# A change to a kernel

A Trainium2 kernel in raw Bass. Each change is traced through the code before it is run; then its result is given, and at the end why.

## The inputs

From the reference program:

~~~python
kernel_name = 'mk_adaln_d1_jaxref_r8_ce9e51'
~~~

The reference program's inputs, by name, type and shape:

~~~text
L0_attn_x: float32 [8, 512, 128]
L0_attn_W_in: float32 [256, 128]
L0_attn_W_state: float32 [128, 128]
L0_attn_W_dt: float32 [128, 128]
L0_attn_b_dt: float32 [128]
L0_attn_A_log: float32 [128]
L0_attn_W_C: float32 [128, 128]
L0_attn_D: float32 [128]
L0_attn_W_out: float32 [128, 128]
L0_ffn_Wq: float32 [128, 128]
L0_ffn_bq: float32 [128]
L0_ffn_Wk: float32 [128, 128]
L0_ffn_bk: float32 [128]
L0_ffn_Wv: float32 [128, 128]
L0_ffn_bv: float32 [128]
L0_ffn_Wo: float32 [128, 128]
L0_ffn_bo: float32 [128]
L0_ffn_Wg: float32 [128, 8]
L0_ffn_bg: float32 [8]
L0_ffn_W1: float32 [8, 128, 512]
L0_ffn_b1: float32 [8, 512]
L0_ffn_W2: float32 [8, 512, 128]
L0_ffn_b2: float32 [8, 128]
L0_ffn_g1: float32 [128]
L0_ffn_be1: float32 [128]
L0_ffn_g2: float32 [128]
L0_ffn_be2: float32 [128]
L0_c: float32 [8, 128]
L0_wmod: float32 [128, 768]
~~~

## The kernel

This version passes the check below. Parts that the changes do not touch are left out, as marked.

~~~python
from contextlib import ExitStack
import concourse.bass as bass
from concourse import mybir
ALU = mybir.AluOpType
ACT = mybir.ActivationFunctionType
AX = mybir.AxisListType
F32 = mybir.dt.float32
F32R = mybir.dt.float32r
I32 = mybir.dt.int32
P = 128
LN_EPS = 1e-5
RATE_EPS = 1e-4
DT_MAX = 10.0
DT_CLAMP = 20.0
MIN_GATE = 0.25
BANK = 512
SMAX_BANKS = 3
PV_AT = 1
STACK_STEP = 2
class Queue:
    def __init__(self, sem):
        self.sem, self.count, self.steps, self.met = sem, 0, [], {}
    def wait(self, *marks):
        for sem, value in marks:
            if self.met.get(sem.name, 0) < value:
                self.met[sem.name] = value
                self.steps.append(lambda e, s=sem, v=value: e.wait_ge(s, v))
    def do(self, instruction, after=(), signal=True):
        self.wait(*after)
        if not signal:
            self.steps.append(instruction)
            return None
        self.count += 1
        self.steps.append(lambda e: instruction(e).then_inc(self.sem, 1))
        return (self.sem, self.count)
    def dma(self, stream, out, in_, after=()):
        self.wait(*after)
        stream.count += 16
        self.steps.append(lambda e: e.dma_start(out, in_).then_inc(stream.sem, 16))
        return (stream.sem, stream.count)
    def play(self, engine):
        for step in self.steps:
            step(engine)
class Stream:
    def __init__(self, sem):
        self.sem, self.count = sem, 0
class Slot:
    def __init__(self, ap):
        self.ap, self.marks, self.held = ap, (), False
    @property
    def free(self):
        return self.marks
    @free.setter
    def free(self, marks):
        self.marks, self.held = tuple(marks), False
class Ring:
    def __init__(self, slots):
        self.slots, self.n = slots, 0
    def ready(self):
        return not all(slot.held for slot in self.slots)
    def take(self):
        assert self.ready(), "all slots taken"
        while self.slots[self.n % len(self.slots)].held:
            self.n += 1
        slot = self.slots[self.n % len(self.slots)]
        self.n += 1
        slot.held = True
        return slot
    def get(self):
        while not self.ready():
            yield
        return self.take()
class Region:
    def __init__(self, nc, start):
        self.nc, self.at = nc, start
    def place(self, name, shape, dtype=F32):
        size = 4
        for n in shape[1:]:
            size *= n
        start = (self.at + 31) // 32 * 32
        self.at = start + size
        assert self.at <= self.nc.sbuf_usable_end, (name, self.at)
        return self.nc.alloc_sbuf_tensor_at(name, shape, dtype, offset=start)
def pause(steps):
    for _ in range(steps):
        yield
def chained(parts):
    for part in parts:
        yield from part
def run_beside(parts, at_once):
    running, parts = [], list(parts)
    while parts or running:
        if parts and len(running) < at_once:
            running.append(parts.pop(0))
        for part in list(running):
            if next(part, "ended") == "ended":
                running.remove(part)
def adaln_block(nc, a, out):
    B, L, D = a["x"].shape
    TB = L // P
    NT = B * TB
    H = 16
    HD = D // H
    G4 = 4
    E, _, FF = a["W1"].shape
    NF = FF // P
    K = 2
    SCORE_SCALE = float(HD) ** -0.5
    DEEP = 4
    LEAD = 24
    NUMBERS = 8
    GROUPS = ((0, B - 2), (B - 2, B))
    assert D == P and L == BANK and H == G4 * G4 and 3 * HD < 32
    tiles_of = [(K * L * (hi - lo) + E * (P - 1)) // P for lo, hi in GROUPS]
    x_tiles = a["x"].rearrange("b (i p) d -> b p i d", p=P)
    out_tiles = out.rearrange("b (i p) d -> b p i d", p=P)
    sorted_x = [nc.dram_tensor(f"sorted_x{n}", [t * P, D], F32).ap() for n, t in enumerate(tiles_of)]
    sorted_y = [nc.dram_tensor(f"sorted_y{n}", [t * P, D], F32).ap() for n, t in enumerate(tiles_of)]
    with ExitStack() as scope:
        sem = lambda name: scope.enter_context(nc.semaphore(name))
        pe, act, dve, pool, sp = (Queue(sem(n)) for n in ("pe_done", "act_done", "dve_done", "pool_done", "sp_done"))
        stream = lambda name: Stream(sem(name))
        s_first, s_ssm, s_consts = stream("first_in"), stream("ssm_weights_in"), stream("consts_in")
        s_zero, s_moe = stream("zeroed"), stream("moe_weights_in")
        s_ones = stream("ones_row_in")
        s_x = [stream(f"x_in_{b}") for b in range(B)]
        s_stack = [stream(f"stack_in_{n}") for n in range(2)]
        s_max = [stream(f"max_in_{n}") for n in range(4)]
        s_scatter = [stream(f"scattered_{n}") for n in range(2)]
        s_load = [stream(f"sorted_x_in_{n}") for n in range(4)]
        s_store = [stream(f"sorted_y_out_{n}") for n in range(4)]
        s_gather = [stream(f"gathered_{n}") for n in range(2)]
        s_out = [stream(f"out_stored_{n}") for n in range(2)]
        psum = scope.enter_context(nc.psum_tensor("psum", [P, 8, BANK], F32))
        banks = [Slot(psum[:, n, :]) for n in range(8)]
        keep = Region(nc, nc.sbuf_base)
        X = keep.place("X", [P, NT, D])
        ident = keep.place("ident", [P, P])
        rows = keep.place("rows", [P, B, 4, D])
        SB, CB, GG, GBE = range(4)
        vec_names = ["b_dt", "A_log", "Dskip", "bq", "bq_rot", "bk", "bk_rot", "bv"]
        vecs = keep.place("vecs_sb", [P, len(vec_names)])
        row_names = ["bo", "g1", "be1", "g2", "be2"]
        row_pack = keep.place("row_pack_sb", [P, len(row_names) * D + 2 * E])
        rowc = row_pack[:, 0:len(row_names) * D].rearrange("p (n d) -> p n d", d=D)
        bg_row = row_pack[:, len(row_names) * D:len(row_names) * D + E]
        pri_row = row_pack[:, len(row_names) * D + E:len(row_names) * D + 2 * E]
        W_Q, W_QR, W_K, W_KR, W_V, W_O = range(6)
        widths = [6 * D, L, L, P, E, E * NF]
        consts = keep.place("consts_sb", [P, sum(widths)])
        Wqkv, cos_t, sin_t, before, Wg, b1c = (consts[:, sum(widths[:n]):sum(widths[:n + 1])] for n in range(len(widths)))
# ... lines 152 to 167 left out
        QS, KS = [None, None], [None, None]
        KS[0] = keep.place("KS0", [P, G4, L], F32R)
        experts_at = keep.at
        QS[0] = keep.place("QS0", [P, H, L], F32R)
        late_at = keep.at
        KS[1] = keep.place("KS1", [P, G4, L], F32R)
        QS[1] = keep.place("QS1", [P, H, L], F32R)
        rest_at = keep.at
        ssm = Region(nc, rest_at)
        gate = ssm.place("gate", [P, B, L])
        Wssm = ssm.place("Wssm", [P, 6, D])
        W_INU, W_GATE, W_STATE, W_DT, W_C, W_OUT = range(6)
# ... lines 180 to 182 left out
        setup = Region(nc, ssm.at)
        ssm_work = [{n: ssm.place(f"{n}_{i}", [P, L]) for n in ("dt", "ed")} for i in range(DEEP)]
        first_pack = setup.place("first_pack_sb", [P, B + 6 * D])
        cT, wmod = first_pack[:, 0:B], first_pack[:, B:B + 6 * D].rearrange("c (n d) -> c n d", n=6)
        silu_c = setup.place("silu_c", [P, B])
        silu_cb = setup.place("silu_cb", [P, B, P])
        bv_b = setup.place("bv_b", [P, P])
        gates = setup.place("gates", [P, 2, B, D])
        gsign = setup.place("gsign", [P, 2, B, D])
        stats_a = setup.place("stats_a", [P, DEEP, TB, 6])
        mv_a = setup.place("mv_a", [P, DEEP, TB, 2])
        rstd_a = setup.place("rstd_a", [P, DEEP, TB])
        xn_a = setup.place("xn_a", [P, DEEP, TB, D])
        early_at = ssm.at
        early = Region(nc, early_at)
        vaug0 = early.place("vaug0", [P, TB, H, 32])
        h2T_slot = Slot(early.place("h2T", [P, L]))
        rope = [early.place(f"rope{i}", [P, L]) for i in range(2)]
        hi = early.place("hi", [P, L], F32R)
        lo = early.place("lo", [P, L], F32R)
        stats_b = early.place("stats_b", [P, 2, TB, 6])
        mv_b = early.place("mv_b", [P, 2, TB, 2])
        rstd_b = early.place("rstd_b", [P, 2, TB])
        constrow = early.place("constrow", [G4 * TB, 2, P])
        col = lambda name: vecs[:, vec_names.index(name):vec_names.index(name) + 1]
        row = lambda name: rowc[:, row_names.index(name), :]
        over_tiles = lambda ap: ap.unsqueeze(1).to_broadcast([P, TB, D])
        tiles = lambda t, b: t[:, b * TB:(b + 1) * TB, :]
        flat = lambda ap: ap.rearrange("p i d -> p (i d)")
        sp.dma(s_first, first_pack[:, :], a["first_pack"])
        first_in = act.dma(s_first, ident[:, :], a["ident"])
        x_in = [sp.dma(s_x[0], tiles(X, 0), x_tiles[0])]
        sp.dma(s_ssm, Wssm[:, :, :], a["ssm_pack"].rearrange("c (n d) -> c n d", d=D))
        sp.dma(s_ssm, vecs[:, :], a["vecs"])
        ssm_in = sp.dma(s_ssm, row_pack[:, :], a["row_pack"].partition_broadcast(P))
        x_in += [sp.dma(s_x[b], tiles(X, b), x_tiles[b]) for b in range(1, B)]
        sp.dma(s_consts, consts[:, :], a["consts"])
        consts_in = sp.dma(s_consts, tile_no[:, :], a["tile_no"][:, 0:max(tiles_of)])
        half_set = dve.do(lambda e: e.memset(half[:, :], -0.5))
        ones_set = dve.do(lambda e: e.memset(ones[:, :], 1.0))
        cleared = [{}, {}]
        def clear_stacks(i):
            for t in (QS[i], KS[i]):
                for j in range(0, t.shape[1], 4):
                    cleared[i] = pool.do(lambda e, t=t, j=j: e.memset(t[:, j:j + 4, :].bitcast(F32), 0.0))
                    yield
        for _ in clear_stacks(0):
            pass
        for n, t in enumerate(tiles_of):
            zeroed = sp.dma(s_zero, sorted_x[n].rearrange("(p r) d -> p (r d)", p=P),
                            QS[0][:, :, :].bitcast(F32).rearrange("p h t -> p (h t)")[:, 0:t * D], [cleared[0]])
        def chain(queue):
            last = [()]
            def step(instruction, after=()):
                mark = queue.do(instruction, [*last[0], *after])
                last[0] = (mark,)
                return mark
            return step
        def normalise(src, dst, stats, mv, rstd, after, free):
            for i in range(TB):
                seen = dve.do(lambda e, i=i: e.bn_stats(stats[:, i, :], src[:, i, :]), [*after, *free])
            for i in range(TB):
                summed = dve.do(lambda e, i=i: e.bn_aggr(mv[:, i, :], stats[:, i, :]), [seen])
            with_eps = pool.do(lambda e: e.tensor_scalar(rstd[:, :], mv[:, :, 1], LN_EPS, None, ALU.add), [summed])
            powered = pool.do(lambda e: e.tensor_tensor(rstd[:, :], rstd[:, :], half[:, :], ALU.pow), [with_eps, half_set])
            yield
            yield
            yield
            for i in range(TB):
                done = dve.do(lambda e, i=i: e.tensor_scalar(
                    dst[:, i, :], src[:, i, :], mv[:, i, 0:1], rstd[:, i:i + 1], ALU.subtract, ALU.mult), [powered])
            return done
        def transpose_tiles(src, bank, after):
            for i in range(TB):
                done = pe.do(lambda e, i=i: e.transpose(bank.ap[:, i * P:(i + 1) * P], src(i), ident[:, :]),
                             [*after, *bank.free], signal=i == TB - 1)
            return done
        def per_tile_product(bank, lhsT, rhs, after, width=D):
            for i in range(TB):
                done = pe.do(lambda e, i=i: e.matmul(bank.ap[:, i * width:(i + 1) * width], lhsT(i), rhs, start=True, stop=True),
                             [*after, *bank.free], signal=i == TB - 1)
            return done
# ... lines 265 to 267 left out
        mod_sa = dve.do(lambda e: e.tensor_copy(modc[:, 0, :], banks[0].ap[:, 0:B]), [mods])
        mod_ready = dve.do(lambda e: e.tensor_scalar(modc[:, 1, :], banks[0].ap[:, B:2 * B], 1.0, None, ALU.add), [mods])
        banks[0].free = (mod_sa, mod_ready)
        made_ready = {}
        def make_rows():
            for b in range(B):
                spread = dve.do(lambda e, b=b: e.tensor_scalar(silu_cb[:, b, :], ones[:, :], silu_c[:, b:b + 1], None, ALU.mult), [silued, ones_set])
            yield
            for b in range(B):
# ... lines 277 to 288 left out
            yield
            m = dve.do(lambda e: e.tensor_scalar(g, g, MIN_GATE, None, ALU.max), [m])
            yield
            m = dve.do(lambda e: e.scalar_tensor_tensor(out=g, in0=sgn, scalar=-1.0, in1=g, op0=ALU.add, op1=ALU.mult), [m])
            gates_ready = m
            yield
            made_ready["cb"] = pool.do(lambda e: e.tensor_scalar(rows[:, :, CB, :], rows[:, :, CB, :], 1.0, 1.0, ALU.add, ALU.mult), [sb_cb])
            over_rows = lambda ap: ap.unsqueeze(1).to_broadcast([P, B, D])
            made_ready["Wout"] = dve.do(lambda e: e.tensor_tensor(Wout_b[:, :, :], gates[:, 0, :, :], over_rows(Wssm[:, W_OUT, :]), ALU.mult), [gates_ready, ssm_in])
            yield
            gg = pool.do(lambda e: e.tensor_tensor(rows[:, :, GG, :], gates[:, 1, :, :], over_rows(row("g2")), ALU.mult), [gates_ready, ssm_in, gb_in])
            made_ready["gg"] = pool.do(lambda e: e.tensor_tensor(rows[:, :, GBE, :], gates[:, 1, :, :], over_rows(row("be2")), ALU.mult), [gg])
            fused_bank = banks[6]
            for n, wi in enumerate((W_STATE, W_DT)):
                fused = pe.do(lambda e, n=n, wi=wi: e.matmul(fused_bank.ap[:, n * D:(n + 1) * D], Wssm[:, W_INU, :], Wssm[:, wi, :], start=True, stop=True), [ssm_in, *fused_bank.free])
            made_ready["fused"] = dve.do(lambda e: e.tensor_copy(Wfused[:, :, :].rearrange("p n d -> p (n d)"), fused_bank.ap[:, 0:2 * D]), [fused])
            fused_bank.free = (made_ready["fused"],)
            m = dve.do(lambda e: e.scalar_tensor_tensor(out=rate3[:, 0:1], in0=col("A_log"), scalar=-1.0, in1=col("A_log"), op0=ALU.mult, op1=ALU.min), [ssm_in])
            made_ready["A"] = dve.do(lambda e: e.tensor_scalar(rate3[:, 1:2], col("A_log"), 0.0, None, ALU.max), [m])
            yield from clear_stacks(1)
            bv_spread = dve.do(lambda e: e.tensor_scalar(bv_b[:, :], ones[:, :], col("bv"), None, ALU.mult), [ssm_in, ones_set])
            row_bank = banks[7]
            bv_wo = pe.do(lambda e: e.matmul(row_bank.ap[:, 0:D], bv_b[:, :], Wqkv[:, W_O, :], start=True, stop=True), [bv_spread, consts_in, *row_bank.free])
            made_ready["attn_row"] = dve.do(lambda e: e.tensor_tensor(attn_row[:, :], row_bank.ap[:, 0:D], row("bo"), ALU.add), [bv_wo])
            row_bank.free = (made_ready["attn_row"],)
            yield
        hT_in, gated, x2_in = {}, {}, {}
        a_free = [() for _ in range(DEEP)]
        turn_banks, gate_banks = Ring(banks[0:3]), Ring(banks[3:6])
        def first_part(b):
            s = b % DEEP
            xn = xn_a[:, s]
            normed = yield from normalise(tiles(X, b), xn, stats_a[:, s], mv_a[:, s], rstd_a[:, s], [x_in[b]], a_free[s])
            yield
            bank = turn_banks.take()
            turned = transpose_tiles(lambda i: xn[:, i, :], bank, [normed, first_in])
            a_free[s] = (turned,)
            yield
# ... lines 327 to 334 left out
            out_bank.free = (gated[b],)
        run_beside([make_rows()] + [first_part(b) for b in range(B)], DEEP + 1)
        first_done = [(q.sem, q.count) for q in (pe, act, dve, pool)]
        act.steps.append(lambda e: e.preload_act_table_set("natural_log_exp_and_others"))
        m = act.do(lambda e: e.activation(rate3[:, 2:3], rate3[:, 0:1], ACT.Exp), [made_ready["A"]])
# ... lines 340 to 343 left out
        for bank in banks:
# ... lines 345 to 347 left out
        ssm_ends = []
        def second_part(b):
            s = b % DEEP
            dt, ed, z = ssm_work[s]["dt"], ssm_work[s]["ed"], gate[:, b, :]
            free = ssm_free[s]
            bank_dt = dt_banks.take()
            p_dt = pe.do(lambda e: e.matmul(bank_dt.ap, Wfused[:, 1, :], hT[:, b, :], start=True, stop=True), [hT_in[b], made_ready["fused"], *bank_dt.free])
            yield
            m = dve.do(lambda e: e.tensor_scalar(dt[:, :], bank_dt.ap, col("b_dt"), DT_CLAMP, ALU.add, ALU.min), [p_dt, *free["dt"]])
            bank_dt.free = (m,)
            yield
            m = act.do(lambda e: e.activation(ed[:, :], dt[:, :], ACT.Exp), [m, *free["ed"]])
            m = act.do(lambda e: e.activation(dt[:, :], ed[:, :], ACT.Ln, bias=1.0), [m])
            yield
            m = pool.do(lambda e: e.tensor_scalar(ed[:, :], dt[:, :], DT_MAX, negrate[:, 0:1], ALU.min, ALU.mult), [m, rate_ready])
            yield
            m = act.do(lambda e: e.activation(ed[:, :], ed[:, :], ACT.Exp), [m])
            bank_b = b_banks.take()
            p_b = pe.do(lambda e: e.matmul(bank_b.ap, Wfused[:, 0, :], hT[:, b, :], start=True, stop=True), [*bank_b.free])
            yield
            m = dve.do(lambda e: e.tensor_scalar(ed[:, :], ed[:, :], 0.0, 1.0, ALU.max, ALU.min), [m])
            m = dve.do(lambda e: e.scalar_tensor_tensor(out=dt[:, :], in0=ed[:, :], scalar=-1.0, in1=bank_b.ap, op0=ALU.add, op1=ALU.mult), [m, p_b])
            bank_b.free = (m,)
            yield
            m = dve.do(lambda e: e.tensor_tensor_scan(dt[:, :], ed[:, :], dt[:, :], 0.0, ALU.mult, ALU.subtract), [m])
            free["ed"] = (m,)
            yield
            bank_y = y_banks.take()
            p_y = pe.do(lambda e: e.matmul(bank_y.ap, Wssm[:, W_C, :], dt[:, :], start=True, stop=True), [m, *bank_y.free])
            free["dt"] = (p_y,)
            yield
            m = dve.do(lambda e: e.tensor_tensor(z, bank_y.ap, z, ALU.mult), [p_y, gated[b]])
            bank_y.free = (m,)
            yield
            m = dve.do(lambda e: e.scalar_tensor_tensor(out=z, in0=hT[:, b, :], scalar=col("Dskip"), in1=z, op0=ALU.mult, op1=ALU.add), [m])
            yield
            bank_o = o_banks.take()
            p_o = per_tile_product(bank_o, lambda i: z[:, i * P:(i + 1) * P], Wout_b[:, b, :], [m, made_ready["Wout"]])
            yield
            x2_in[b] = dve.do(lambda e: e.tensor_tensor(flat(tiles(X, b)), flat(tiles(X, b)), bank_o.ap, ALU.add), [p_o])
            bank_o.free = (x2_in[b],)
            ssm_ends[:] = [x2_in[b], p_o]
        HI1, HI2, LO, MAXROW = 0, HD, 2 * HD, 3 * HD
        VW = 32
        ones_row, zero_row = constrow[:, 1, :], constrow[:, 0, :]
        row_set = [dve.do(lambda e: e.memset(zero_row, 0.0), first_done), dve.do(lambda e: e.memset(ones_row, 1.0), first_done)]
        for i in range(2):
            for g in range(G4):
                r = 32 * g + MAXROW
                ones_in = sp.dma(s_ones, KS[i][r:r + 1, :, :].bitcast(F32), ones_row, [*row_set, cleared[i], zeroed])
        v_ones = pool.do(lambda e: e.memset(vaug0[:, :, :, HD:VW], 0.0), first_done)
        v_ones = pool.do(lambda e: e.memset(vaug0[:, :, :, HD:HD + 1], 1.0), [v_ones])
        v_set = [(v_ones,), None]
        stack_read = [(), ()]
        v_read = [(), ()]
        held = {k: () for k in ("hi", "lo", "max0", "max1", "oT", "ao0", "ao1", "rs", "rope0", "rope1", "small", "slots")}
        ready, sent, x1_in, routed = {}, {}, {}, {}
        collected = [0] * B
        left = set()
        def prepare(b):
            s, hs = b % 2, tiles(X1, b)
            vaug_b = vaug[s] if b else vaug0
            while b not in x2_in:
                yield
            normed = yield from normalise(tiles(X, b), hs, stats_b[:, 0], mv_b[:, 0], rstd_b[:, 0], [x2_in[b], *(ssm_done if b else first_done)], ())
            m = pool.do(lambda e: e.tensor_tensor(hs, hs, over_tiles(rows[:, b, CB, :]), ALU.mult), [normed, made_ready["cb"]])
            yield
            h2_in = pool.do(lambda e: e.tensor_tensor(hs, hs, over_tiles(rows[:, b, SB, :]), ALU.add), [m])
            yield from pause(5)
            bank, slot = (yield from misc.get()), h2T_slot
            turned = transpose_tiles(lambda i: hs[:, i, :], bank, [h2_in])
            h2T = slot.ap
            h2T_in = act.do(lambda e: e.activation(h2T[:, :], bank.ap, ACT.Copy), [turned, *slot.free])
            bank.free = (h2T_in,)
            yield
            yield
            for n, (wp, wr, bp, br) in enumerate(((W_Q, W_QR, "bq", "bq_rot"), (W_K, W_KR, "bk", "bk_rot"))):
                def rope_half(j, w_, bias, table):
                    bank = yield from misc.get()
                    p = pe.do(lambda e: e.matmul(bank.ap, Wqkv[:, w_, :], h2T[:, :], start=True, stop=True), [h2T_in, *bank.free])
                    m = dve.do(lambda e: e.scalar_tensor_tensor(out=rope[j][:, :], in0=bank.ap, scalar=col(bias), in1=table[:, :],
                                                                op0=ALU.add, op1=ALU.mult), [p, *held[f"rope{j}"]])
                    bank.free = (m,)
                    return m
                m1 = yield from rope_half(0, wp, bp, cos_t)
                yield
                yield
                m2 = yield from rope_half(1, wr, br, sin_t)
                yield
                yield
                m3 = pool.do(lambda e: e.tensor_tensor(rope[0][:, :], rope[0][:, :], rope[1][:, :], ALU.add), [m1, m2])
                held["rope1"] = (m3,)
                yield
                yield
                m4 = dve.do(lambda e: e.tensor_copy(hi[:, :], rope[0][:, :]), [m3, *held["hi"]])
                yield
                m5 = pool.do(lambda e: e.tensor_tensor(lo[:, :], rope[0][:, :], hi[:, :].bitcast(F32), ALU.subtract), [m4, *held["lo"]])
                held["rope0"] = (m5,)
                yield
                while b - 2 not in left and b >= 2:
                    yield
                rows_of = ((HI1, hi), (HI2, hi), (LO, lo)) if n == 0 else ((HI1, hi), (LO, hi), (HI2, lo))
                if n == 0:
                    for g in range(G4):
                        r = 32 * g + MAXROW
                        sp.dma(s_stack[s], QS[s][r:r + 1, g * G4:(g + 1) * G4, :].bitcast(F32), zero_row, [*row_set, cleared[s], zeroed, *stack_read[s]])
                        if g % 2:
                            yield
                for r, part in rows_of:
                    for g in range(G4):
                        r0 = 32 * g + r
                        dst = QS[s][r0:r0 + HD, g * G4:(g + 1) * G4, :] if n == 0 else KS[s][r0:r0 + HD, :, :]
                        stacked = sp.dma(s_stack[s], dst.bitcast(F32), part[32 * g:32 * g + 32, :].bitcast(F32),
                                         [m4 if part is hi else m5, cleared[s], zeroed, *stack_read[s]])
                        if g % STACK_STEP == STACK_STEP - 1:
                            yield
                held["hi"] = held["lo"] = (stacked,)
                yield
            v_bank = yield from misc.get()
            p_v = per_tile_product(v_bank, lambda i: h2T[:, i * P:(i + 1) * P], Wqkv[:, W_V, :], [h2T_in])
            slot.free = (p_v,)
            yield
            v_in = act.do(lambda e: e.activation(vaug_b[:, :, :, 0:HD], v_bank.ap.rearrange("p (i h d) -> p i h d", i=TB, h=H), ACT.Copy), [p_v, *v_set[s], *v_read[s]])
            v_bank.free = (v_in,)
            ready[b] = (stacked, v_in, h2_in)
            yield
        run_beside([*(second_part(b) for b in range(DEEP)), prepare(0), *(second_part(b) for b in range(DEEP, B))], DEEP + 1)
        ssm_done = [*ssm_ends, (pool.sem, pool.count), (act.sem, act.count), (dve.sem, dve.count)]
        for bank in banks:
            bank.free = (*bank.free, *ssm_done)
        mid = Region(nc, rest_at)
        vaug = [vaug0, mid.place("vaug1", [P, TB, H, VW])]
        PT = Ring([Slot(mid.place(f"PT{i}", [P, L])) for i in range(8)])
        turned_x = Ring([Slot(mid.place(f"turned_x{i}", [P, L])) for i in range(2)])
        negmax = mid.place("negmax", [P, 2, G4 * TB])
        maxT = mid.place("maxT", [G4 * TB, 2, P], F32R)
        oT = mid.place("oT", [P, L])
        rsum = mid.place("rsum", [P, TB, G4])
        ao = mid.place("ao", [P, 2, TB, D])
        lg = mid.place("lg", [P, TB, E])
        t8 = mid.place("t8", [P, 2, TB, E])
        t1 = mid.place("t1", [P, 6, TB])
        NTG = max(h - l for l, h in GROUPS) * TB
        sorting = mid
        counts = sorting.place("counts", [P, E * NTG])
# ... lines 493 to 496 left out
        compared = sorting.place("compared", [1, max(tiles_of), E])
        tile_expert = sorting.place("tile_expert", [1, max(tiles_of)])
        assert mid.at <= early_at
        smax_banks, score_banks, pv_banks = Ring(banks[0:SMAX_BANKS]), Ring(banks[SMAX_BANKS:5]), Ring(banks[5:6])
        v_ones = pool.do(lambda e: e.memset(vaug[1][:, :, :, HD:VW], 0.0), ssm_done)
        v_ones = pool.do(lambda e: e.memset(vaug[1][:, :, :, HD:HD + 1], 1.0), [v_ones])
        v_set[1] = (v_ones,)
        def maxima():
            pending = []
            for n, (b, g) in enumerate(units):
                s, t = b % 2, n % 2
                while b not in ready:
                    yield
                for G in range(G4):
                    h = g * G4 + G
                    for i in range(TB):
                        bank = smax_banks.take()
                        p_s = pe.do(lambda e, G=G, h=h, i=i, k=bank, s=s: e.matmul(k.ap, QS[s][:, h, i * P:(i + 1) * P], KS[s][:, G, :], start=True, stop=True),
                                    [ready[b][0], ones_in, *bank.free])
                        found = dve.do(lambda e, c=G * TB + i, k=bank, t=t: e.tensor_reduce(negmax[:, t, c:c + 1], k.ap, AX.X, ALU.max, negate=True), [p_s, *held[f"max{t}"]])
                        bank.free = (found,)
                        if pending and G * TB + i >= 1 and (pending[0][0] or misc.ready()):
                            pending.pop(0)[1]()
                        yield
                state = {}
                def turn(t=t, found=found, state=state):
                    bank = state["bank"] = misc.take()
                    state["turned"] = pe.do(lambda e: e.transpose(bank.ap[0:G4 * TB, 0:P], negmax[:, t, :], ident[:, :]), [found, *bank.free])
                    m = dve.do(lambda e: e.tensor_copy(maxT[:, t, :], bank.ap[0:G4 * TB, 0:P]), [state["turned"], *held[f"max{t}"]])
                    bank.free = (m,)
                    state["m"] = m
                def send(n=n, b=b, g=g, s=s, t=t, state=state, last=p_s):
                    r = 32 * g + MAXROW
                    sent[n] = sp.dma(s_max[n % 4], QS[s][r:r + 1, g * G4:(g + 1) * G4, :].bitcast(F32), maxT[:, t, :].bitcast(F32), [state["m"], last])
                    held[f"max{t}"] = (sent[n],)
                pending = [(False, turn), (True, send)]
            while pending:
                if pending[0][0] or misc.ready():
                    pending.pop(0)[1]()
                yield
        def collect(b, g, t_in):
            yield
            yield
            bank = yield from misc.get()
            turned = transpose_tiles(lambda i: oT[:, i * P:(i + 1) * P], bank, [t_in])
            held["oT"] = (turned,)
            o = bank.ap.rearrange("p (i j r) -> p i j r", i=TB, j=G4)
            yield
            m = dve.do(lambda e: e.reciprocal(rsum[:, :, :].unsqueeze(3), o[:, :, :, HD:HD + 1]), [turned, *held["rs"]])
            dst = ao[:, b % 2, :, 32 * g:32 * g + 32].rearrange("p i (j d) -> p i j d", j=G4)
            m = dve.do(lambda e: e.tensor_tensor(dst, o[:, :, :, 0:HD], rsum[:, :, :].unsqueeze(3).to_broadcast([P, TB, G4, HD]), ALU.mult), [m, *held[f"ao{b % 2}"]])
            bank.free = (m,)
            held["rs"] = (m,)
            held["ao_in"] = m
            collected[b] += 1
        def finish(b):
            hs, s = tiles(X1, b), b % 2
            bank, slot = (yield from misc.get()), turned_x.take()
            turned = transpose_tiles(lambda i: ao[:, s, i, :], bank, [held["ao_in"]])
            held[f"ao{s}"] = (turned,)
            m = act.do(lambda e: e.activation(slot.ap[:, :], bank.ap, ACT.Copy), [turned, *slot.free])
            bank.free = (m,)
            added = pool.do(lambda e: e.tensor_tensor(hs, hs, over_tiles(attn_row[:, :]), ALU.add), [ready[b][2], made_ready["attn_row"]])
            yield
            yield
            out_bank = yield from misc.get()
            p_o = per_tile_product(out_bank, lambda i: slot.ap[:, i * P:(i + 1) * P], Wqkv[:, W_O, :], [m])
            slot.free = (p_o,)
# ... lines 565 to 567 left out
            yield
            dst = tiles(X1, b)
            normed = yield from normalise(hs, dst, stats_b[:, 1], mv_b[:, 1], rstd_b[:, 1], [m], ())
            m = pool.do(lambda e: e.tensor_tensor(dst, dst, over_tiles(row("g1")), ALU.mult), [normed])
            yield
            x1_in[b] = pool.do(lambda e: e.tensor_tensor(dst, dst, over_tiles(row("be1")), ALU.add), [m])
            yield from pause(6)
        def route(b):
            bank, slot = (yield from misc.get()), turned_x.take()
            turned = transpose_tiles(lambda i: X1[:, b * TB + i, :], bank, [x1_in[b]])
            x1T_in = act.do(lambda e: e.activation(slot.ap[:, :], bank.ap, ACT.Copy), [turned, *slot.free])
            bank.free = (x1T_in,)
            yield
            yield
            gate_bank = yield from misc.get()
            p_g = per_tile_product(gate_bank, lambda i: slot.ap[:, i * P:(i + 1) * P], Wg[:, :], [x1T_in], width=E)
            slot.free = (p_g,)
# ... lines 585 to 590 left out
            v = chain(dve)
            m = v(lambda e: e.tensor_tensor(lg[:, :, :], gate_bank.ap[:, 0:TB * E].rearrange("p (i e) -> p i e", e=E), erow(bg_row[:, :]), ALU.add), [p_g, *held["small"]])
            gate_bank.free = (m,)
            v(lambda e: e.tensor_reduce(top, lg[:, :, :], AX.X, ALU.max))
            m = v(lambda e: e.tensor_tensor(lg[:, :, :], lg[:, :, :], wide(top), ALU.subtract))
            m = act.do(lambda e: e.activation(lg[:, :, :], lg[:, :, :], ACT.Exp), [m])
            yield
# ... lines 598 to 615 left out
            for k, best in enumerate((best0, best1)):
                m = v(lambda e, k=k, best=best: e.tensor_tensor(share[k][:, b * TB:(b + 1) * TB], best, inverse, ALU.mult))
            held["small"] = (m,)
            routed[b] = m
            yield
        scattered, tiles_known = {}, {}
        def sort_tokens(n, ring):
# ... lines 623 to 627 left out
            v = chain(dve)
            v(lambda e: e.tensor_tensor(run, hot[0][:, :, t0:t0 + nt], hot[1][:, :, t0:t0 + nt], ALU.add), [routed[b1 - 1], *held["slots"]])
            bank_r, bank_c = (yield from ring.get()), (yield from ring.get())
            p_r = pe.do(lambda e: e.matmul(bank_r.ap[:, 0:E * nt], before[:, :], flat_r, start=True, stop=True), [(dve.sem, dve.count), *bank_r.free])
            p_c = pe.do(lambda e: e.matmul(bank_c.ap[:, 0:E * nt], ones[:, :], flat_r, start=True, stop=True), [*bank_c.free])
# ... lines 633 to 640 left out
            v(lambda e: e.tensor_copy(n_of[:, 0:1], last[:, 0:1]))
            v(lambda e: e.tensor_tensor(n_of[:, 1:E], last[:, 1:E], last[:, 0:E - 1], ALU.subtract))
            v(lambda e: e.tensor_scalar(tmp, n_of, float(P - 1), None, ALU.add))
            v(lambda e: e.tensor_copy(e8i[:, :], tmp))
            yield
            v(lambda e: e.tensor_scalar(e8i[:, :], e8i[:, :], P.bit_length() - 1, None, ALU.logical_shift_right))
            v(lambda e: e.tensor_copy(tiles_e, e8i[:, :]))
            v(lambda e: e.tensor_tensor_scan(ends, ones[:, 0:E], tiles_e, 0.0, ALU.mult, ALU.add))
            yield
            v(lambda e: e.tensor_tensor(tmp, ends, tiles_e, ALU.subtract))
            v(lambda e: e.scalar_tensor_tensor(out=start, in0=tmp, scalar=float(P), in1=last, op0=ALU.mult, op1=ALU.subtract))
            v(lambda e: e.tensor_tensor(start, start, n_of, ALU.add))
            yield
            v(lambda e: e.tensor_tensor(run, run, cnt, ALU.subtract))
            v(lambda e: e.tensor_tensor(run, run, start.unsqueeze(2).to_broadcast([P, E, nt]), ALU.add))
            yield
# ... lines 657 to 668 left out
            v(lambda e: e.tensor_reduce(tile_expert[:, 0:nj], cmp, AX.X, ALU.add))
            v(lambda e: e.tensor_scalar(tile_expert[:, 0:nj], tile_expert[:, 0:nj], float(E - 1), None, ALU.min))
            tiles_known[n] = v(lambda e: e.tensor_copy(expert_of[n][:, :], tile_expert[:, 0:nj]))
            held["slots"] = (tiles_known[n],)
            yield
            for t in range(t0, t0 + nt):
                for k in range(K):
                    pool.wait(placed, zeroed, x1_in[b1 - 1])
                    s_scatter[n].count += 16
                    pool.steps.append(lambda e, t=t, k=k: e.indirect_dma_start(
                        sorted_x[n], bass.IndirectOffsetOnAxis(ap=slot_of[k][:, t:t + 1], axis=0), X1[:, t, :], None).then_inc(s_scatter[n].sem, 16))
                    yield
            scattered[n] = (s_scatter[n].sem, s_scatter[n].count)
        units = [(b, g) for b in range(B) for g in range(G4)]
        ahead = maxima()
        preparing = chained(prepare(b) for b in range(1, B))
        for _ in range(LEAD):
            next(ahead)
# ... lines 687 to 692 left out
        assert B % 2 == 0
        def step_first(parts):
            while parts:
                if next(parts[0], "ended") != "ended":
                    return
                parts.pop(0)
        def step_later():
            step_first(collecting)
            step_first(later)
        def after_collect(b):
            while collected[b] < G4:
                yield
            yield from finish(b)
        for n, (b, g) in enumerate(units):
            s = b % 2
            acc = pv_banks.take()
            def values(kt, slots):
                for G, (slot, mark) in enumerate(slots):
                    h = g * G4 + G
                    last = pe.do(lambda e, G=G, h=h, t=slot, s=s, acc=acc: e.matmul(
                        acc.ap[32 * G:32 * G + 32, :], vaug[s][:, kt, h, :], t.ap[:, :], start=kt == 0, stop=kt == TB - 1),
                        [mark, ready[b][1], *acc.free])
                    slot.free = (last,)
                return last
            waiting = None
            for kt in range(TB):
                slots = []
                for G in range(G4):
                    h = g * G4 + G
# ... lines 722 to 726 left out
                    slots.append((slot, m))
                    if waiting and G == PV_AT:
                        values(*waiting)
                    next(preparing, None)
                    next(ahead, None)
                    step_later()
                waiting = (kt, slots)
            last = values(*waiting)
            t_in = act.do(lambda e, k=acc: e.activation(oT[:, :], k.ap, ACT.Copy), [last, *held["oT"]])
# ... lines 736 to 765 left out
        for bank in banks[0:6]:
# ... lines 767 to 775 left out
            def expert(engine, j):
                j0 = j // NUMBERS * NUMBERS
                key = (engine, j0)
                if key not in numbers:
                    _, numbers[key] = nc.values_load_multi_w_load_instructions(
                        expert_of[n][0:1, j0:min(nj, j0 + NUMBERS)], engines=[engine], min_val=0, max_val=E - 1)
                return numbers[key][j - j0]
            def load(j):
                slot = xs.take()
                live[j] = {"x": slot, "x_in": sp.dma(s_load[j % 4], slot.ap[:, :], sorted_x[n][j * P:(j + 1) * P, :], [scattered[n], *slot.free])}
            def turn(j):
                t, bank, slot = live[j], x_banks.take(), xsT.take()
                p = pe.do(lambda e: e.transpose(bank.ap[:, 0:P], t["x"].ap[:, :], ident[:, :]), [t["x_in"], *bank.free])
                t["x"].free = (p,)
                t["xT"], t["xT_in"] = slot, dve.do(lambda e: e.tensor_copy(slot.ap[:, :], bank.ap[:, 0:P]), [p, *slot.free])
                bank.free = (t["xT_in"],)
            def up(j):
                t, bank, slot = live[j], h_banks.take(), raw.take()
                pe.wait(t["xT_in"], moe_in, tiles_known[n], *bank.free)
                def product(e):
                    return e.matmul(bank.ap, t["xT"].ap[:, :], W1[:, bass.ds(expert(mybir.EngineType.PE, j), 1), :].rearrange("p o f -> p (o f)"), start=True, stop=True)
                p = pe.do(product)
                t["xT"].free = (p,)
                t["raw"], t["raw_in"] = slot, dve.do(lambda e: e.tensor_copy(slot.ap[:, :], bank.ap), [p, *slot.free])
                bank.free = (t["raw_in"],)
            def turn_hidden(j):
                t, bank, slot = live[j], ht_banks.take(), act_h.take()
                p = transpose_tiles(lambda f: t["raw"].ap[:, f * P:(f + 1) * P], bank, [t["raw_in"]])
                t["raw"].free = (p,)
                act.wait(p, tiles_known[n], *slot.free)
                for f in range(NF):
                    def gelu(e, f=f):
                        return e.activation(slot.ap[:, f, :], bank.ap[:, f * P:(f + 1) * P], ACT.Gelu,
                                            bias=b1c[:, bass.ds(expert(mybir.EngineType.Activation, j), 1), f:f + 1].rearrange("p o f -> p (o f)"))
                    m = act.do(gelu)
                bank.free = (m,)
                t["h"], t["h_in"] = slot, m
# ... lines 813 to 818 left out
                def add_b2(e):
                    return e.tensor_tensor(slot.ap[:, :], bank.ap[:, 0:D], b2_rows[:, bass.ds(expert(mybir.EngineType.DVE, j), 1), :].rearrange("p o d -> p (o d)"), ALU.add)
# ... lines 821 to 830 left out
        def combine(b, n):
            s = b % 2
            t0 = b * TB
            for k in range(K):
                for i in range(TB):
                    pool.wait(*stored[n].values(), *back_free[s])
                    s_gather[s].count += 16
                    pool.steps.append(lambda e, k=k, i=i: e.indirect_dma_start(
                        back[k][:, s, i, :], None, sorted_y[n], bass.IndirectOffsetOnAxis(ap=slot_of[k][:, t0 + i:t0 + i + 1], axis=0)).then_inc(s_gather[s].sem, 16))
                    yield
            fetched = (s_gather[s].sem, s_gather[s].count)
# ... lines 842 to 865 left out
        for bank in banks[6:8]:
# ... lines 867 to 874 left out
        run_beside([combine(b, 1) for b in range(*GROUPS[1])], 2)
        sp.wait(*[(t.sem, t.count) for t in s_out])
        block = scope.enter_context(nc.Block())
        @block.sync
        def _(engine):
            sp.play(engine)
        @block.scalar
        def _(engine):
            act.play(engine)
        @block.vector
        def _(engine):
            dve.play(engine)
        @block.gpsimd
        def _(engine):
            pool.play(engine)
        @block.tensor
        def _(engine):
            pe.play(engine)
def _layout(inputs):
    import numpy as np
    g = {k: np.asarray(v) for k, v in inputs.items()}
    B, L, D = g["L0_attn_x"].shape
    E, _, FF = g["L0_ffn_W1"].shape
    H, HD = 16, D // 16
# ... lines 899 to 925 left out
def kernel(**inputs):
    import concourse.bacc as _bacc
    from concourse import mybir as _mybir
    from concourse.bass_utils import run_bass_kernel_spmd as _run
    arrays = _layout(inputs)
    nc = _bacc.Bacc("TRN2", target_bir_lowering=False, num_devices=1)
    aps = {k: nc.dram_tensor(f"in_{k}", v.shape, _mybir.dt.from_np(v.dtype), kind="ExternalInput").ap() for k, v in arrays.items()}
    out = nc.dram_tensor("out_0", arrays["x"].shape, _mybir.dt.float32, kind="ExternalOutput").ap()
    adaln_block(nc, aps, out)
    r = _run(nc, [{f"in_{k}": v for k, v in arrays.items()}], core_ids=[0])
    return r.results[0]["out_0"]
~~~

## The check

Each version is built for the chip and then run in the instruction-level simulator with its race detector on. The run must end, and the outputs must be finite and agree with the reference within bounds. A version can fail by a data race, a semaphore race, a deadlock, NaN or inf, wrong values, a read of memory that it has not written, or a refusal by the build. The simulator fills memory that was never written with NaN and refuses most reads of bytes that still belong to an earlier tile. The race detector takes semaphore waits and drains, with what follows from them, as order. Queue order serves between TensorE's matmuls and transposes, except in the row-tile case below; on another engine it does not order a compute instruction's write after an earlier compute instruction's read, whatever the distance. It also counts as data races, when nothing orders them, two engines on one PSUM bank and 32-partition quadrant, reads included; two matmuls from different row tiles of one tiling mode into one bank and quadrant; and two Pool instructions in which different Q7 cores both read or both write the same 16 partitions, the cores being counted from each operand's start partition. A wait on an engine's compute instruction covers its earlier compute instructions. Most reads of SBUF or PSUM bytes last written under another tensor's name are refused, padding included.

## Change 1, to the kernel above

~~~diff
--- before.py
+++ after.py
@@ -122,9 +122,9 @@
         stream = lambda name: Stream(sem(name))
         s_first, s_ssm, s_consts = stream("first_in"), stream("ssm_weights_in"), stream("consts_in")
         s_zero, s_moe = stream("zeroed"), stream("moe_weights_in")
-        s_ones = stream("ones_row_in")
+        s_ones = [stream(f"ones_row_in_{n}") for n in range(2)]
         s_x = [stream(f"x_in_{b}") for b in range(B)]
-        s_stack = [stream(f"stack_in_{n}") for n in range(2)]
+        s_stack = [[stream(f"{part}_stack_in_{n}") for part in ("q", "k")] for n in range(2)]
         s_max = [stream(f"max_in_{n}") for n in range(4)]
         s_scatter = [stream(f"scattered_{n}") for n in range(2)]
         s_load = [stream(f"sorted_x_in_{n}") for n in range(4)]
@@ -198,8 +198,8 @@
         vaug0 = early.place("vaug0", [P, TB, H, 32])
         h2T_slot = Slot(early.place("h2T", [P, L]))
         rope = [early.place(f"rope{i}", [P, L]) for i in range(2)]
-        hi = early.place("hi", [P, L], F32R)
-        lo = early.place("lo", [P, L], F32R)
+        hi_of = [early.place(f"hi{n}", [P, L], F32R) for n in range(2)]
+        lo_of = [early.place(f"lo{n}", [P, L], F32R) for n in range(2)]
         stats_b = early.place("stats_b", [P, 2, TB, 6])
         mv_b = early.place("mv_b", [P, 2, TB, 2])
         rstd_b = early.place("rstd_b", [P, 2, TB])
@@ -305,7 +305,6 @@
             fused_bank.free = (made_ready["fused"],)
             m = dve.do(lambda e: e.scalar_tensor_tensor(out=rate3[:, 0:1], in0=col("A_log"), scalar=-1.0, in1=col("A_log"), op0=ALU.mult, op1=ALU.min), [ssm_in])
             made_ready["A"] = dve.do(lambda e: e.tensor_scalar(rate3[:, 1:2], col("A_log"), 0.0, None, ALU.max), [m])
-            yield from clear_stacks(1)
             bv_spread = dve.do(lambda e: e.tensor_scalar(bv_b[:, :], ones[:, :], col("bv"), None, ALU.mult), [ssm_in, ones_set])
             row_bank = banks[7]
             bv_wo = pe.do(lambda e: e.matmul(row_bank.ap[:, 0:D], bv_b[:, :], Wqkv[:, W_O, :], start=True, stop=True), [bv_spread, consts_in, *row_bank.free])
@@ -391,16 +390,18 @@
         VW = 32
         ones_row, zero_row = constrow[:, 1, :], constrow[:, 0, :]
         row_set = [dve.do(lambda e: e.memset(zero_row, 0.0), first_done), dve.do(lambda e: e.memset(ones_row, 1.0), first_done)]
-        for i in range(2):
+        def set_ones(i):
             for g in range(G4):
                 r = 32 * g + MAXROW
-                ones_in = sp.dma(s_ones, KS[i][r:r + 1, :, :].bitcast(F32), ones_row, [*row_set, cleared[i], zeroed])
+                ones_in[i] = sp.dma(s_ones[i], KS[i][r:r + 1, :, :].bitcast(F32), ones_row, [*row_set, cleared[i], zeroed])
+        ones_in = [None, None]
+        set_ones(0)
         v_ones = pool.do(lambda e: e.memset(vaug0[:, :, :, HD:VW], 0.0), first_done)
         v_ones = pool.do(lambda e: e.memset(vaug0[:, :, :, HD:HD + 1], 1.0), [v_ones])
         v_set = [(v_ones,), None]
         stack_read = [(), ()]
         v_read = [(), ()]
-        held = {k: () for k in ("hi", "lo", "max0", "max1", "oT", "ao0", "ao1", "rs", "rope0", "rope1", "small", "slots")}
+        held = {k: () for k in ("parts0", "parts1", "max0", "max1", "oT", "ao0", "ao1", "rs", "rope0", "rope1", "small", "slots")}
         ready, sent, x1_in, routed = {}, {}, {}, {}
         collected = [0] * B
         left = set()
@@ -422,6 +423,7 @@
             yield
             yield
             for n, (wp, wr, bp, br) in enumerate(((W_Q, W_QR, "bq", "bq_rot"), (W_K, W_KR, "bk", "bk_rot"))):
+                hi, lo = hi_of[n], lo_of[n]
                 def rope_half(j, w_, bias, table):
                     bank = yield from misc.get()
                     p = pe.do(lambda e: e.matmul(bank.ap, Wqkv[:, w_, :], h2T[:, :], start=True, stop=True), [h2T_in, *bank.free])
@@ -439,39 +441,43 @@
                 held["rope1"] = (m3,)
                 yield
                 yield
-                m4 = dve.do(lambda e: e.tensor_copy(hi[:, :], rope[0][:, :]), [m3, *held["hi"]])
-                yield
-                m5 = pool.do(lambda e: e.tensor_tensor(lo[:, :], rope[0][:, :], hi[:, :].bitcast(F32), ALU.subtract), [m4, *held["lo"]])
+                m4 = dve.do(lambda e, hi=hi: e.tensor_copy(hi[:, :], rope[0][:, :]), [m3, *held[f"parts{n}"]])
+                yield
+                m5 = pool.do(lambda e, hi=hi, lo=lo: e.tensor_tensor(lo[:, :], rope[0][:, :], hi[:, :].bitcast(F32), ALU.subtract), [m4, *held[f"parts{n}"]])
                 held["rope0"] = (m5,)
                 yield
                 while b - 2 not in left and b >= 2:
                     yield
                 rows_of = ((HI1, hi), (HI2, hi), (LO, lo)) if n == 0 else ((HI1, hi), (LO, hi), (HI2, lo))
-                if n == 0:
+                if n == 0 and b >= 2:
                     for g in range(G4):
                         r = 32 * g + MAXROW
-                        sp.dma(s_stack[s], QS[s][r:r + 1, g * G4:(g + 1) * G4, :].bitcast(F32), zero_row, [*row_set, cleared[s], zeroed, *stack_read[s]])
+                        sp.dma(s_stack[s][n], QS[s][r:r + 1, g * G4:(g + 1) * G4, :].bitcast(F32), zero_row, [*row_set, cleared[s], zeroed, *stack_read[s]])
                         if g % 2:
                             yield
-                for r, part in rows_of:
-                    for g in range(G4):
+                for g in range(G4):
+                    for r, part in rows_of:
                         r0 = 32 * g + r
                         dst = QS[s][r0:r0 + HD, g * G4:(g + 1) * G4, :] if n == 0 else KS[s][r0:r0 + HD, :, :]
-                        stacked = sp.dma(s_stack[s], dst.bitcast(F32), part[32 * g:32 * g + 32, :].bitcast(F32),
-                                         [m4 if part is hi else m5, cleared[s], zeroed, *stack_read[s]])
-                        if g % STACK_STEP == STACK_STEP - 1:
+                        stacked = sp.dma(s_stack[s][n], dst.bitcast(F32), part[32 * g:32 * g + 32, :].bitcast(F32),
+                                        [m4 if part is hi else m5, cleared[s], zeroed, *stack_read[s]])
+                        if r == LO:
                             yield
-                held["hi"] = held["lo"] = (stacked,)
-                yield
+                    if g % 2:
+                        yield
+                held[f"parts{n}"] = (stacked,)
+                yield
+            q_stacked, = held["parts0"]
             v_bank = yield from misc.get()
             p_v = per_tile_product(v_bank, lambda i: h2T[:, i * P:(i + 1) * P], Wqkv[:, W_V, :], [h2T_in])
             slot.free = (p_v,)
             yield
             v_in = act.do(lambda e: e.activation(vaug_b[:, :, :, 0:HD], v_bank.ap.rearrange("p (i h d) -> p i h d", i=TB, h=H), ACT.Copy), [p_v, *v_set[s], *v_read[s]])
             v_bank.free = (v_in,)
-            ready[b] = (stacked, v_in, h2_in)
-            yield
-        run_beside([*(second_part(b) for b in range(DEEP)), prepare(0), *(second_part(b) for b in range(DEEP, B))], DEEP + 1)
+            ready[b] = (stacked, v_in, h2_in, q_stacked)
+            yield
+        run_beside([*(second_part(b) for b in range(DEEP)), prepare(0), clear_stacks(1), *(second_part(b) for b in range(DEEP, B))], DEEP + 2)
+        set_ones(1)
         ssm_done = [*ssm_ends, (pool.sem, pool.count), (act.sem, act.count), (dve.sem, dve.count)]
         for bank in banks:
             bank.free = (*bank.free, *ssm_done)
@@ -512,7 +518,7 @@
                     for i in range(TB):
                         bank = smax_banks.take()
                         p_s = pe.do(lambda e, G=G, h=h, i=i, k=bank, s=s: e.matmul(k.ap, QS[s][:, h, i * P:(i + 1) * P], KS[s][:, G, :], start=True, stop=True),
-                                    [ready[b][0], ones_in, *bank.free])
+                                    [ready[b][0], ready[b][3], ones_in[s], *bank.free])
                         found = dve.do(lambda e, c=G * TB + i, k=bank, t=t: e.tensor_reduce(negmax[:, t, c:c + 1], k.ap, AX.X, ALU.max, negate=True), [p_s, *held[f"max{t}"]])
                         bank.free = (found,)
                         if pending and G * TB + i >= 1 and (pending[0][0] or misc.ready()):
~~~

### Trace

1. The hunks in order.
- Streams: `s_ones` becomes two, `s_stack` becomes `[n][part]`, four in all.
- `early`: `hi`, `lo` become `hi_of[0..1]`, `lo_of[0..1]`, 2048 B each. `stats_b` to `constrow` move up 4096 B.
- `make_rows` loses `clear_stacks(1)`.
- `set_ones(i)` replaces the loop, `ones_in` becomes a list, and `held` gets `parts0`, `parts1`.
- `prepare`: `hi, lo` are chosen per n, the zero row is written only for b >= 2, the stack DMAs go g-outer, and `ready` gains `q_stacked`.
- `run_beside` gains `clear_stacks(1)` and width DEEP + 2. `set_ones(1)` follows it.
- `maxima` waits on both stack marks and on `ones_in[s]`.

2. Semaphores. For b = 0, part q has 4 g × 3 rows = 12 DMAs, so `s_stack[0][0]` reaches 192; k does the same on `s_stack[0][1]`. For b = 2, q adds 4 zero rows and 12 copies, reaching 448. Can an increment of b = 2 meet a wait for 192? The DMAs of b = 2 wait on `*stack_read[s]`, and generation holds until `b - 2` is in `left`. Where `stack_read` is set is left out. The DVE and Pool waits on `held["parts0"]` occur at b = 1, before `m4` and `m5`, and SP waits for those before it issues b = 1's copies, hence before b = 2's. The only waited values are full totals of a part. Three more semaphores stay small beside the 256 on the core, of which some are reserved.

3. Does PE see all of QS and KS? `ready[b][0]` is now the k mark alone, since `stacked` ends with n = 1. q's count would not be waited on without `ready[b][3]`; `maxima` lists both. `q_stacked, = held["parts0"]` unpacks a one-element tuple set by this same b, as prepares are chained. Later score matmuls sit on the same PE queue behind those waits. Their own lines are partly left out.

4. `hi`/`lo` reuse. The b = 1, n = 0 write of `hi_of[0]` waits for `parts0`, the full q count of b = 0, so every DMA reading `hi_of[0]` and `lo_of[0]` has landed. The `lo` write carries the same wait. For n = 1 the mark is `parts1`. The lambdas bind `hi=hi`, `lo=lo`, so deferred play takes the right pair, and `part is hi` compares the local. `rope[0]` is rewritten only after `held["rope0"]`, which is `m5`, itself after `m4`.

5. The dropped zero row. For b = 0 and 1, who writes QS row 32g+24? `clear_stacks` memsets all 128 partitions of QS and KS to 0.0, and `send` writes that row for unit g only after `last=p_s` of that unit. So the maxima of b = 0 and 1 read zero there. For b = 2 the row holds old maxima, and the `b >= 2` branch zeroes it on the q stream, counted by `q_stacked`. Rows 25 to 31 keep the memset zeros.

6. Moved clear. `clear_stacks(1)` makes 4 QS steps and 1 KS step on Pool. Users of `cleared[1]` are `set_ones(1)`, generated after `run_beside` has drained every part, and `prepare(b)` for odd b, from `prepare(1)` on, later still. All take the final mark rather than the initial `{}`. `prepare(0)` and `set_ones(0)` use `cleared[0]`. The printed lines place QS[1] and KS[1] below `rest_at`, apart from `ssm`, `setup` and `early`. `first_done` no longer covers the clear, but `ssm_done` and the explicit marks do. `zeroed` reads QS[0] only.

7. Width 6. Could five `second_part`s collide on slots or banks? Starts fall at rounds 1 to 4, prepare at 5, clear at 6. Clear ends at its sixth call, round 11. `second_part(0)` has 11 yields and ends at round 12. Round 12 appends part 4 at the list's end, so part 0 finishes before part 4 takes its first step; part 5 joins in round 13, where part 1 ends first, and so on to part 7 in round 15. `dt_banks` is held for one round, with neighbours staggered as before. `ssm_free[0]` already holds part 0's marks. No assertion in `take` fires on this pattern, though the ring sizes are left out.

8. Ones rows. `ones_in[i]` is the fourth DMA on its own stream, value 64. PE waits for `ones_in[s]` in full. `set_ones(1)` writes partitions 24, 56, 88, 120 of KS[1], which the stack copies (rows 0 to 23 of each 32) never touch. SP waiting there for `cleared[1]` depends on Pool's memsets and on the Pool work queued ahead of them, with its waits, all generated before `set_ones(1)`, so no cycle forms.

9. Lookahead. `maxima` needs `prepare(1)` before its turn. Old copy yields were 3 × 2 = 6 per n; new ones are 4 after `LO` plus 2 at odd g, again 6. K's `rows_of` also has `LO` exactly once per g. With the zero-row yields gone for b = 1, prepare is two steps shorter; for b >= 2 it is equal. The lead is not worsened.

10. Aliasing in `early`. With B = 8, `setup` spans about 32.9 kB from its start. `early` begins 16384 B in, so `hi_of[0]` covers about 30720 to 32768 and `hi_of[1]` 32768 to 34816, touching the tail of `xn_a`. Their writes follow `m3`, `h2T_in` and a normalise that waits for `first_done`, which covers the readers of `xn_a`. `constrow` is written after `first_done` too. Bytes are written under the new names before each read: `m4` fills hi, `m5` fills lo.

11. Space. Growth is 4096 B. The total needs the omitted `keep` and `ssm` placements. A rough reading with B = 8 and E = 8, guessing sizes for the hidden names, lands within a few kB below the 208 KiB that the Trainium skill's SBUF page gives as usable. It cannot be formed exactly, so the `place` assertion remains a residual risk and not a finding. `assert mid.at <= early_at` is unaffected, because `early_at` does not move.

12. Weighing. No race, count error or unwritten read follows from the printed lines. The riskiest new access is PE's read of QS while only the k stream would be waited on; `[ready[b][0], ready[b][3], ones_in[s], *bank.free]` closes it. Next is the missing zero row for b < 2, closed by the memset with `cleared[s]`. The forecast is a pass, with a build refusal for space as the main alternative.

Verdict before the run: it passes the check (chance of passing: 85 in 100).

### Result

The version passed the check.

## Why change 1 passed

A near version failed with a semaphore race:

~~~text
SemaphoreRace: DVE (I-5792) waits for semaphore $121 stack_in_1 >= 192, which can be met by SP (I-222) (incremented it to 16), SP (I-223) (incremented it to 32), SP (I-225) (incremented it to 48), SP (I-226) (incremented it to 64), SP (I-227) (incremented it to 80), SP (I-228) (incremented it to 96), SP (I-229) (incremented it to 112), SP (I-230) (incremented it to 128), SP (I-231) (incremented it to 144), SP (I-232) (incremented it to 160), SP (I-233) (incremented it to 176), SP (I-234) (incremented it to 192) and also by SP (I-236) (incremented it to 208), SP (I-237) (incremented it to 224), SP (I-242) (incremented it to 240), SP (I-243) (incremented it to 256), SP (I-244) (incremented it  [cut]
~~~

From that version to this one:

~~~diff
--- before.py
+++ after.py
@@ -125,5 +125,5 @@
         s_ones = [stream(f"ones_row_in_{n}") for n in range(2)]
         s_x = [stream(f"x_in_{b}") for b in range(B)]
-        s_stack = [stream(f"stack_in_{n}") for n in range(2)]
+        s_stack = [[stream(f"{part}_stack_in_{n}") for part in ("q", "k")] for n in range(2)]
         s_max = [stream(f"max_in_{n}") for n in range(4)]
         s_scatter = [stream(f"scattered_{n}") for n in range(2)]
@@ -453,5 +453,5 @@
                     for g in range(G4):
                         r = 32 * g + MAXROW
-                        sp.dma(s_stack[s], QS[s][r:r + 1, g * G4:(g + 1) * G4, :].bitcast(F32), zero_row, [*row_set, cleared[s], zeroed, *stack_read[s]])
+                        sp.dma(s_stack[s][n], QS[s][r:r + 1, g * G4:(g + 1) * G4, :].bitcast(F32), zero_row, [*row_set, cleared[s], zeroed, *stack_read[s]])
                         if g % 2:
                             yield
@@ -460,5 +460,5 @@
                         r0 = 32 * g + r
                         dst = QS[s][r0:r0 + HD, g * G4:(g + 1) * G4, :] if n == 0 else KS[s][r0:r0 + HD, :, :]
-                        stacked = sp.dma(s_stack[s], dst.bitcast(F32), part[32 * g:32 * g + 32, :].bitcast(F32),
+                        stacked = sp.dma(s_stack[s][n], dst.bitcast(F32), part[32 * g:32 * g + 32, :].bitcast(F32),
                                         [m4 if part is hi else m5, cleared[s], zeroed, *stack_read[s]])
                         if r == LO:
@@ -468,4 +468,5 @@
                 held[f"parts{n}"] = (stacked,)
                 yield
+            q_stacked, = held["parts0"]
             v_bank = yield from misc.get()
             p_v = per_tile_product(v_bank, lambda i: h2T[:, i * P:(i + 1) * P], Wqkv[:, W_V, :], [h2T_in])
@@ -474,5 +475,5 @@
             v_in = act.do(lambda e: e.activation(vaug_b[:, :, :, 0:HD], v_bank.ap.rearrange("p (i h d) -> p i h d", i=TB, h=H), ACT.Copy), [p_v, *v_set[s], *v_read[s]])
             v_bank.free = (v_in,)
-            ready[b] = (stacked, v_in, h2_in)
+            ready[b] = (stacked, v_in, h2_in, q_stacked)
             yield
         run_beside([*(second_part(b) for b in range(DEEP)), prepare(0), clear_stacks(1), *(second_part(b) for b in range(DEEP, B))], DEEP + 2)
@@ -518,5 +519,5 @@
                         bank = smax_banks.take()
                         p_s = pe.do(lambda e, G=G, h=h, i=i, k=bank, s=s: e.matmul(k.ap, QS[s][:, h, i * P:(i + 1) * P], KS[s][:, G, :], start=True, stop=True),
-                                    [ready[b][0], ones_in[s], *bank.free])
+                                    [ready[b][0], ready[b][3], ones_in[s], *bank.free])
                         found = dve.do(lambda e, c=G * TB + i, k=bank, t=t: e.tensor_reduce(negmax[:, t, c:c + 1], k.ap, AX.X, ALU.max, negate=True), [p_s, *held[f"max{t}"]])
                         bank.free = (found,)
~~~

The easiest place to break was the early reuse of `hi_of[0]`. Both `m4` and `m5` of the next block wait on `held["parts0"]`, the count after q's 12 copies (12 × 16 = 192), while k's copies may also be in flight.

In the near version q and k shared `stack_in_1`. The message says the DVE wait for 192 can be met by q's increments up to 192 (SP I-222 to I-234) and also by k's, 208 and on (I-236 onwards; the q and k labels are likely). Early k increments can stand in for a q copy that has not landed, and then DVE rewrites `hi` under that copy. The rule comes from the message, and the Trainium skill's DMA page describes the same effect: when two DMAs in flight share one semaphore, increments of the later one can fill the count that a wait for the earlier one expects.

Here `sp.dma(s_stack[s][n], ...)` puts k on its own semaphore, so 192 on q's needs all twelve copies. The next q increments on that semaphore are two blocks later. SP issues them only after the intervening block's copies, which wait for `m4` and `m5`, behind the DVE and Pool waits.

With the streams split, the k mark no longer counts q's increments, so `ready[b][3]` restores PE's wait for QS. PE's own waits are safe from later increments too: SP issues those behind the same `m4` and `m5`, hence after the increments that PE's waits count.

On a chip. No chip run of this version is shown, and a pass in the simulator leaves that open.

The trace in hindsight. The forecast was right. Step 2 decided it: 192 and 448 recount correctly, and the order through `m4` and `m5` holds. It says that k uses `s_stack[0][1]` but never spells out that k's increments would otherwise meet q's wait. Step 12 ranks the missing QS wait highest; that is a real risk, closed by `ready[b][3]`, but the near run failed on the shared count. Step 2 left `stack_read` open, step 7 the ring sizes, and step 11 guessed sizes. The pass settles all three for the checker: no race reported, no `take` assertion, and the build had space.

To carry over. When a change adds a wait for part of a DMA stream's count while later DMAs on that stream may be in flight, check that each later increment is ordered after the wait or after the increments that the wait counts. If the stream is split, check that each consumer now waits on every part whose data or buffers it uses.
